# A change to a kernel

A Trainium2 kernel in Tile for eight cores. Each change is traced through the code before it is run; then its result is given, and at the end why.

## The inputs

From the reference program:

~~~python
kernel_name = 'mk_flamingo_gated_d1_seqx_r8_b3ad37'
~~~

The reference program's inputs, by name, type and shape, before any split over the cores:

~~~text
x: bfloat16 [4, 256, 256]
ctx_1024: bfloat16 [4, 256, 128]
g_xattn: bfloat16 [1]
g_ffn: bfloat16 [1]
L0_xattn_in_proj_w: bfloat16 [256, 128]
L0_xattn_conv_w: bfloat16 [256, 4]
L0_xattn_conv_b: bfloat16 [256]
L0_xattn_x_proj_w: bfloat16 [40, 256]
L0_xattn_dt_proj_w: bfloat16 [256, 8]
L0_xattn_dt_proj_b: bfloat16 [256]
L0_xattn_A_log: bfloat16 [256, 16]
L0_xattn_D: bfloat16 [256]
L0_ffn_gate_w: bfloat16 [8, 256]
L0_ffn_shared_wg: bfloat16 [352, 256]
L0_ffn_shared_wu: bfloat16 [352, 256]
L0_ffn_shared_wd: bfloat16 [256, 352]
L0_ffn_exp_wg: bfloat16 [8, 176, 256]
L0_ffn_exp_wu: bfloat16 [8, 176, 256]
L0_ffn_exp_wd: bfloat16 [8, 256, 176]
~~~

## The kernel

This version passes the check below.

~~~python
import numpy as np
import ml_dtypes
from concourse import mybir
from concourse.libnrt import (
    TRN2_NUM_CORES_PER_NODE,
    PhysicalAddress,
    get_dma_mask_from_physical,
    logical_to_physical_core_id,
)
from concourse.kernels.custom_comms.operand import DstId, remote_transfer
ACT = mybir.ActivationFunctionType
ALU = mybir.AluOpType
F32 = mybir.dt.float32
BF16 = mybir.dt.bfloat16
F32R = mybir.dt.float32r
POOL = mybir.EngineType.Pool
GROUPS = [list(range(8))]
ARMS = 4 * TRN2_NUM_CORES_PER_NODE
ALL = ("core_a", "core_b", "hbm")
BATCH = ("core_a", "core_b")
CUTS = ((0, 32), (32, 80), (80, 128))
FE, FS, FP = 176, 44, 224
FH = FP // 2
NE, NT = FE // 16, FP // 16
WG, WU, WD, WQ = 0, 1, 4 * NT, 6 * NT
WSLOT = 16 * WQ
FG = ((0, 4), (4, 8), (8, 11), (11, 14))
def input_shard_spec():
    return {
        "x": (BATCH, "hbm", None),
        "ctx_1024": (BATCH, None, None),
        "L0_xattn_dt_proj_w": ("hbm", None),
        "L0_xattn_dt_proj_b": ("hbm",),
        "L0_xattn_A_log": ("hbm", None),
            "L0_ffn_shared_wg": (ALL, None),
        "L0_ffn_shared_wu": (ALL, None),
        "L0_ffn_shared_wd": (ALL, None),
        "L0_ffn_exp_wg": (ALL, None, None),
        "L0_ffn_exp_wu": (ALL, None, None),
        "L0_ffn_exp_wd": (None, ALL, None),
    }
def _core(arm, rank):
    lg = arm.logical - arm.logical % 8 + rank
    return logical_to_physical_core_id(lg, arm.node_id_4 & 1, trn_type="TRN2")
def _engines(src, dst, n, taken=0):
    free = get_dma_mask_from_physical(src, dst) & ~taken
    mine = [e for e in range(16) if free >> e & 1][:n]
    assert len(mine) == n
    return sum(1 << e for e in mine)
def _send(arm, rank, engines, sem, src, dst):
    pa = PhysicalAddress.from_phys(_core(arm, rank))
    return remote_transfer(
        dst_ids=[DstId(rid=pa.rid, pnc=pa.pnc)],
        dma_engine_mask=engines,
        remote_sem=sem,
        src=src,
        dst=dst,
    )
def _constants():
    p = np.arange(128)
    m8 = (p[:, None] % 8 == np.arange(8)[None, :]).astype(np.float32)
    g16 = (p[:, None] // 8 == np.arange(16)[None, :]).astype(np.float32)
    return np.concatenate([m8, g16], axis=1).astype(ml_dtypes.bfloat16)
def kernel(tc, ins, outs):
    nc = tc.nc
    engines = {
        mybir.EngineType.PE,
        mybir.EngineType.Activation,
        mybir.EngineType.DVE,
        mybir.EngineType.Pool,
        mybir.EngineType.SP,
    }
    with tc.sbuf_pool(name="sb", bufs=1) as sb, tc.psum_pool(name="ps", bufs=1) as ps:
        with tc.manual_schedule(engines=engines):
            _kernel(tc, nc, ins, outs[0], sb, ps)
def _kernel(tc, nc, ins, out, sb, ps):
    x, ctx = ins["x"], ins["ctx_1024"]
    const_d = nc.inline_tensor(_constants(), name="kconst")
    def T(shape, dt, name, **k):
        return sb.tile(shape, dt, name=name, **k)
    def bank(tag, name, shape, dt=F32, bufs=None):
        return ps.tile(shape, dt, name=name, tag=tag, bufs=bufs)
    V, S, G, P = nc.vector, nc.scalar, nc.gpsimd, nc.tensor
    cw = T([128, 2, 4], BF16, "cw")
    win = T([128, 2, 128], BF16, "win")
    ctxn = T([128, 2, 128], BF16, "ctxn")
    xr = T([128, 256], BF16, "xr")
    xp = T([40, 256], BF16, "xp")
    dtw = T([128, 8], BF16, "dtw")
    cst = T([128, 24], BF16, "cst")
    sel = T([128, 16, 128], BF16, "sel")
    nw = [T([FH, 2, 256], BF16, f"nw{i}") for i in range(2)]
    nde = T([32, 8, FE], BF16, "nde")
    nds = T([32, 8, FP - FE], BF16, "nds")
    dmy = T([128, 256], BF16, "dmy")
    V.memset(dmy[:].bitcast(F32), 0.0)
    V.memset(nds[:, :, FS:], 0.0)
    for i in range(2):
        V.memset(nw[i][96:FH, 1, :].bitcast(F32), 0.0)
    alog = T([128, 16], BF16, "alog")
    gw = T([8, 256], BF16, "gw")
    cb = T([128, 2], BF16, "cb")
    dtb = T([128, 1], BF16, "dtb")
    gg = T([128, 2], BF16, "gg")
    dvec = T([128, 2], BF16, "dvec")
    nc.sync.dma_start(out=cw[:], in_=ins["L0_xattn_conv_w"].rearrange("(p a) k -> p a k", a=2))
    S.dma_start(out=win[:], in_=ins["L0_xattn_in_proj_w"].rearrange("(p a) d -> p a d", a=2))
    nc.sync.dma_start(out=ctxn[:], in_=ctx[0].rearrange("(p a) d -> p a d", a=2))
    nc.sync.dma_start(out=dtw[:], in_=ins["L0_xattn_dt_proj_w"][:, :])
    nc.sync.dma_start(out=xp[:], in_=ins["L0_xattn_x_proj_w"][:, :])
    for i, k in enumerate("gu"):
        we = ins[f"L0_ffn_exp_w{k}"][0]
        nc.sync.dma_start(out=nw[i][:, 0, :], in_=we[0:FH, :])
        nc.sync.dma_start(out=nw[i][0 : FE - FH, 1, :], in_=we[FH:FE, :])
        nc.sync.dma_start(out=nw[i][FE - FH : FE - FH + FS, 1, :], in_=ins[f"L0_ffn_shared_w{k}"][:, :])
        if not i:
            nc.sync.dma_start(out=xr[:], in_=x[0])
    nc.sync.dma_start(out=cst[:], in_=const_d[:, :])
    nc.sync.dma_start(out=nde[:], in_=ins["L0_ffn_exp_wd"].rearrange("r d f -> d r f"))
    nc.sync.dma_start(out=nds[:, :, 0:FS], in_=ins["L0_ffn_shared_wd"].rearrange("d (r f) -> d r f", r=8))
    nc.sync.dma_start(out=gw[:], in_=ins["L0_ffn_gate_w"][:, :])
    S.preload_act_table_set("silu_and_others")
    m8 = cst[:, 0:8]
    g16 = cst[:, 8:24]
    def warm(n, dst, first=True):
        for _ in range(n):
            P.matmul(dst, lhsT=dmy[:, 0:128], rhs=dmy[:, 0 : dst.shape[-1]], start=first, stop=first, skip_group_check=not first)
    ident = T([128, 128], BF16, "ident")
    G.memset(ident[:].bitcast(F32), 0.0)
    G.affine_select(
        out=ident[:], in_=ident[:], pattern=[[-1, 128]], compare_op=ALU.not_equal, fill=1.0, base=0, channel_multiplier=1
    )
    G.dma_start(out=cb[:], in_=ins["L0_xattn_conv_b"].rearrange("(p a) -> p a", a=2))
    G.dma_start(out=gg[:, 0:1], in_=ins["g_xattn"][:].partition_broadcast(128))
    G.dma_start(out=gg[:, 1:2], in_=ins["g_ffn"][:].partition_broadcast(128))
    G.dma_start(out=dtb[:], in_=ins["L0_xattn_dt_proj_b"].rearrange("(p o) -> p o", o=1))
    G.dma_start(out=alog[:], in_=ins["L0_xattn_A_log"][:, :])
    G.dma_start(out=dvec[:], in_=ins["L0_xattn_D"].rearrange("(p a) -> p a", a=2))
    ihb = T([128, 2, 128], BF16, "ihb")
    G.memset(ihb[:].bitcast(F32), 0.0)
    for arm in tc.SwitchCoreId([POOL], n=ARMS):
        h = arm.logical % 2
        for c in range(2):
            G.affine_select(
                out=ihb[:, c, :],
                in_=ihb[:, c, :],
                pattern=[[-1, 128]],
                compare_op=ALU.not_equal,
                fill=1.0,
                base=c - 128 * h,
                channel_multiplier=2,
            )
    ones = T([128, 1], F32, "ones")
    V.memset(ones[:], 1.0)
    nhalf = T([128, 1], F32, "nhalf")
    V.memset(nhalf[:], -0.5)
    epsc = T([128, 1], F32, "epsc")
    V.memset(epsc[:], 1e-5)
    ebase = T([128, 2], F32, "ebase")
    V.memset(ebase[:], float(np.exp(-1.0)))
    ebig = T([128, 16], F32, "ebig")
    V.memset(ebig[:], float(np.exp(1.0)))
    g16f = T([128, 16], F32, "g16f")
    io8 = T([128, 8], F32, "io8")
    dA = T([128, 16, 256], F32, "dA")
    V.memset(dA[:, :, 0:1], 0.0)
    mine = T([128, WSLOT], BF16, "mine")
    mq = mine[:].rearrange("p (i q) -> p i q", q=WQ)
    ctxT = T([128, 260], F32R, "ctxT")
    V.tensor_copy(out=ctxT[:, 0:4], in_=dmy[:, 0:4])
    every = T([128, 8, WSLOT], BF16, "every")
    yex = T([128, 2, 128], F32, "yex")
    fin = [T([hi - lo, 7, 256], BF16, f"fin{lo}") for lo, hi in CUTS]
    wb = bank("y", "wb", [128, 256])
    warm(10, wb[:])
    identf = T([128, 128], F32, "identf")
    V.tensor_copy(out=identf[:], in_=ident[:])
    centre = T([128, 2, 128], F32R, "centre")
    V.tensor_scalar(out=centre[:, 0, :], in0=ident[:], scalar1=-1.0 / 256, scalar2=None, op0=ALU.add)
    V.tensor_scalar(out=centre[:, 1, :], in0=ident[:], scalar1=0.0, scalar2=-1.0 / 256, op0=ALU.mult, op1=ALU.add)
    identr = T([128, 128], F32R, "identr")
    V.tensor_copy(out=identr[:], in_=ident[:])
    wdg = T([128, 2, 4, 128], BF16, "wdg")
    for c, lo, hi in ((0, 0, 2), (0, 2, 4), (1, 0, 4)):
        V.tensor_tensor(
            out=wdg[:, c, lo:hi],
            in0=ident[:].unsqueeze(1).to_broadcast([128, hi - lo, 128]),
            in1=cw[:, c, lo:hi].unsqueeze(2).to_broadcast([128, hi - lo, 128]),
            op=ALU.mult,
        )
    wT = T([128, 2, 512], F32R, "wT")
    ih = T([128, 2, 128], F32R, "ih")
    dD = T([128, 2, 128], F32R, "dD")
    ctp = bank("m", "ctp", [128, 256], BF16, 2)
    wps = [bank("a", f"wp{c}", [128, 512], bufs=2) for c in range(2)]
    for i in range(2):
        P.matmul(
            wps[0][:, 256 * i : 256 * i + 256],
            lhsT=win[:, 0, :],
            rhs=wdg[:, 0, 2 * i : 2 * i + 2].rearrange("p k e -> p (k e)"),
            start=True,
            stop=True,
        )
    for a in range(2):
        P.transpose(out=ctp[:, a * 128 : (a + 1) * 128], in_=ctxn[:, a, :], identity=ident[:])
    P.matmul(wps[1][:], lhsT=win[:, 1, :], rhs=wdg[:, 1].rearrange("p k e -> p (k e)"), start=True, stop=True)
    zst = T([128, 6], F32, "zst")
    zmv = T([128, 2], F32, "zmv")
    zrs = T([128, 1], F32, "zrs")
    znm = T([128, 1], F32, "znm")
    zmr = T([128, 1], F32, "zmr")
    zve = T([128, 1], F32, "zve")
    zd = T([128, 128], F32R, "zd")
    zs = T([128, 256], F32R, "zs")
    tg = T([128, 2], F32, "tg")
    u = T([128, 2, 256], F32R, "u")
    dtT = T([8, 128], BF16, "dtT")
    bcw = T([128, 2, 2, 16, 8], F32R, "bcw")
    w2 = T([128, 2, 128], F32R, "w2")
    xpe = xp[:].rearrange("r (p a) -> r a p", a=2)
    def conv(c):
        xc = bank("b", f"xc{c}", [128, 256], bufs=3)
        for k in range(4):
            P.matmul(xc[:], lhsT=wT[:, c, k * 128 : (k + 1) * 128], rhs=ctxT[:, 1 + k : 257 + k], start=k == 0, stop=k == 3)
        S.activation(out=u[:, c, :], in_=xc[:], func=ACT.Silu, bias=cb[:, c : c + 1])
    V.tensor_copy(
        out=ctxT[:, 4:260].rearrange("q (p a) -> q a p", a=2), in_=ctp[:].rearrange("q (a p) -> q a p", a=2)
    )
    for i in range(2):
        S.copy(out=wT[:, 0, 256 * i : 256 * i + 256], in_=wps[0][:, 256 * i : 256 * i + 256])
    for i in range(2):
        S.copy(out=wT[:, 1, 256 * i : 256 * i + 256], in_=wps[1][:, 256 * i : 256 * i + 256])
    S.activation(out=tg[:], in_=gg[:], func=ACT.Tanh)
    V.tensor_copy(out=ih[:], in_=ihb[:])
    conv(0)
    dtp = bank("m", "dtp", [8, 128], BF16, 2)
    P.transpose(out=dtp[:], in_=dtw[:], identity=ident[:])
    V.tensor_copy(out=dtT[:], in_=dtp[:])
    conv(1)
    S.preload_act_table_set("softplus")
    G.tensor_copy(
        out=sel[:].rearrange("e j (n i) -> e j n i", i=8),
        in_=ident[:].rearrange("e (j i) -> e j i", i=8).unsqueeze(2).to_broadcast([128, 16, 16, 8]),
    )
    w2p = bank("m", "w2p", [128, 2, 128], F32, 2)
    for c in range(2):
        P.matmul(w2p[:, c, :], lhsT=xpe[0:8, c, :], rhs=dtT[:], start=True, stop=True)
    xpt = bank("m", "xpt", [128, 2, 40], BF16, 2)
    for c in range(2):
        P.transpose(out=xpt[:, c, :], in_=xpe[:, c, :], identity=ident[0:40, 0:40])
    V.bn_stats(out=zst[:], in_=xr[:])
    V.tensor_scalar(out=zd[:], in0=identf[:], scalar1=tg[:, 0:1], scalar2=None, op0=ALU.mult)
    V.bn_aggr(out=zmv[:], in_=zst[:])
    V.tensor_copy(out=w2[:], in_=w2p[:])
    V.tensor_scalar(out=zve[:], in0=zmv[:, 1:2], scalar1=1e-5, scalar2=None, op0=ALU.add)
    dtf = T([128, 1], F32, "dtf")
    V.tensor_copy(out=dtf[:], in_=dtb[:])
    V.tensor_copy(out=g16f[:], in_=g16)
    for c in range(2):
        V.tensor_copy(
            out=bcw[:, c].rearrange("p w n i -> p (w n) i"), in_=xpt[:, c, 8:40].unsqueeze(2).to_broadcast([128, 32, 8])
        )
    wtps = []
    def turn(i):
        wtp = bank("a", f"wtp{i}", [128, 2, 2, FH], BF16, 2)
        wtps.append(wtp)
        for k in range(2):
            for a in range(2):
                P.transpose(out=wtp[:, k, a, :], in_=nw[i][:, a, k * 128 : (k + 1) * 128], identity=ident[0:FH, 0:FH])
    turn(0)
    def keep(i, copy):
        src = wtps[i][:].rearrange("p k a f -> p k (a f)")
        for o, n, lo, hi in ((2 * NE * i, NE, 0, FE), (4 * NE + 6 * i, 3, FE, FP)):
            copy(
                out=mq[:, :, o : o + 2 * n].rearrange("p i (k j) -> p k i j", k=2),
                in_=src[:, :, lo:hi].rearrange("p k (i j) -> p k i j", j=n),
            )
    aexp = T([128, 16], F32, "aexp")
    G.tensor_tensor(out=aexp[:], in0=ebig[:], in1=alog[:], op=ALU.pow)
    am = T([128, 16, 8], F32, "am")
    G.tensor_tensor(
        out=am[:],
        in0=aexp[:].unsqueeze(2).to_broadcast([128, 16, 8]),
        in1=m8.unsqueeze(1).to_broadcast([128, 16, 8]),
        op=ALU.mult,
    )
    dvf = T([128, 2], F32, "dvf")
    dp = bank("b", "dp", [128, 256], bufs=3)
    uo = bank("b", "uo", [128, 256], bufs=3)
    for c in range(2):
        P.matmul(dp[:], lhsT=w2[:, c, :], rhs=u[:, c, :], start=c == 0, stop=c == 1)
    for c in range(2):
        P.matmul(uo[:], lhsT=ih[:, c, :], rhs=u[:, c, :], start=c == 0, stop=c == 1)
    bcr = T([128, 2, 256], BF16, "bcr")
    bps = [bank("m", f"bp{w}", [128, 256], F32, 2) for w in range(2)]
    for w in range(2):
        for c in range(2):
            P.matmul(
                bps[w][:], lhsT=bcw[:, c, w].rearrange("p n i -> p (n i)"), rhs=u[:, c, :], start=c == 0, stop=c == 1
            )
    turn(1)
    arp = bank("y", "arp", [128, 16])
    P.matmul(arp[:], lhsT=am[:].rearrange("p n i -> p (n i)"), rhs=g16f[:], start=True, stop=True)
    uob = T([128, 256], BF16, "uob")
    delta = T([128, 256], BF16, "delta")
    arep = T([128, 16], F32, "arep")
    S.activation(out=delta[:], in_=dp[:], func=ACT.Softplus, bias=dtf[:])
    S.preload_act_table_set("exp_and_others")
    V.tensor_copy(out=uob[:], in_=uo[:])
    keep(0, V.tensor_copy)
    G.tensor_tensor(out=zrs[:], in0=zve[:], in1=nhalf[:], op=ALU.pow)
    G.tensor_tensor(out=znm[:], in0=zmv[:, 0:1], in1=zrs[:], op=ALU.mult)
    G.tensor_scalar(out=zmr[:], in0=znm[:], scalar1=-1.0, scalar2=None, op0=ALU.mult)
    G.tensor_copy(out=dvf[:], in_=dvec[:])
    for c in range(2):
        G.tensor_scalar(out=dD[:, c, :], in0=ihb[:, c, :], scalar1=dvf[:, c : c + 1], scalar2=None, op0=ALU.mult)
    du = T([128, 256], BF16, "du")
    V.tensor_tensor(out=du[:], in0=uob[:], in1=delta[:], op=ALU.mult)
    V.tensor_copy(out=bcr[:, 0, :], in_=bps[0][:])
    V.tensor_scalar(out=arep[:], in0=arp[:], scalar1=-1.0, scalar2=None, op0=ALU.mult)
    keep(1, V.tensor_copy)
    def gather_weights():
        with tc.collective(replica_groups=GROUPS, shared_outs=[every[:]], sems=1, stream="w") as cc:
            inc = cc.remote_dma_broadcast_einops(every[:], mine[:], remote_sem=cc.sems[0], repeat="R p f -> S p R f")
            cc.wait_inc(cc.sems[0], inc, acquire=[every[:]])
    dus = T([128, 16, 256], BF16, "dus")
    dbu = T([128, 16, 256], BF16, "dbu")
    hs = T([128, 16, 256], BF16, "hs")
    hc = T([128, 16, 256], BF16, "hc")
    groups = [[0], [1], [2]] + [[j, j + 1] for j in range(3, 15, 2)] + [[15]]
    NG = len(groups)
    on_dve = {0, 1}
    c_pool = {5, 6}
    drs, urs = {}, {}
    def js_of(g):
        return slice(groups[g][0], groups[g][-1] + 1)
    def flat(t, g):
        return t[:, js_of(g), :].rearrange("p j l -> p (j l)")
    def spread(tag, dst, src, g, bufs):
        dst[g] = bank(tag, f"{tag}r{g}", [128, len(groups[g]), 256], bufs=bufs)
        for i, j in enumerate(groups[g]):
            P.matmul(dst[g][:, i, :], lhsT=sel[:, j, :], rhs=src[:], start=True, stop=True)
    def drep(g):
        spread("a", drs, delta, g, 2)
    def urep(g):
        spread("b", urs, du, g, 3)
    def decay(g):
        for i, j in enumerate(groups[g]):
            S.activation(out=dA[:, j, 1:256], in_=drs[g][:, i, 1:256], func=ACT.Exp, scale=arep[:, j : j + 1])
    def bmul(g):
        brep = bcr[:, 0:1, :].to_broadcast([128, len(groups[g]), 256])
        if g in on_dve:
            V.tensor_tensor(out=dbu[:, js_of(g), :], in0=urs[g][:], in1=brep, op=ALU.mult)
        else:
            S.copy(out=dus[:, js_of(g), :], in_=urs[g][:])
            G.tensor_tensor(out=dbu[:, js_of(g), :], in0=dus[:, js_of(g), :], in1=brep, op=ALU.mult)
    def scan(g):
        V.tensor_tensor_scan(
            out=flat(hs, g), data0=flat(dA, g), data1=flat(dbu, g), initial=0.0, op0=ALU.mult, op1=ALU.add
        )
    def cmul(g):
        e = G if g in c_pool else V
        e.tensor_tensor(
            out=hc[:, js_of(g), :],
            in0=hs[:, js_of(g), :],
            in1=bcr[:, 1:2, :].to_broadcast([128, len(groups[g]), 256]),
            op=ALU.mult,
        )
    def ysum(g):
        for j in groups[g]:
            for t in range(2):
                P.matmul(
                    yT[:, t, 8 * j : 8 * j + 8],
                    lhsT=hc[:, j, t * 128 : (t + 1) * 128],
                    rhs=m8,
                    start=False,
                    stop=g == NG - 1,
                    skip_group_check=True,
                )
    zg = T([128, 256], F32, "zg")
    gT = T([128, 2, 8], F32R, "gT")
    gT0 = T([128, 2, 8], F32R, "gT0")
    tails = {g: [] for g in range(NG)}
    for g in (0, 1, 2, 3, 4, 5, 7, 8, 6):
        tails[min(g + 2 + 2 * (g in c_pool), NG - 1)].append(g)
    drep(0)
    decay(0)
    drep(1)
    decay(1)
    S.copy(out=bcr[:, 1, :], in_=bps[1][:])
    urep(0)
    urep(1)
    urep(2)
    bmul(0)
    bmul(1)
    bmul(2)
    for g in range(NG):
        if g + 2 < NG:
            drep(g + 2)
        if g + 3 < NG:
            urep(g + 3)
        if g:
            if g + 2 < NG:
                decay(g + 2)
            if g + 3 < NG:
                bmul(g + 3)
        else:
            bmul(3)
            decay(2)
        scan(g)
        if g == 1:
            wtd = bank("m", "wtd", [128, NT, 32], BF16, 2)
            for j in range(NT):
                src, n, o = (nde, NE, j) if j < NE else (nds, 3, j - NE)
                P.transpose(
                    out=wtd[:, j, :],
                    in_=src[:].rearrange("d r (i j) -> d (r i) j", j=n)[:, :, o],
                    identity=ident[0:32, 0:32],
                )
            S.copy(
                out=mq[:, :, WD:WQ].rearrange("p i (j e) -> p i j e", e=2),
                in_=wtd[:].rearrange("p j (i e) -> p i j e", e=2),
            )
        if g == 2:
            gather_weights()
        if g == 4:
            G.iota(io8[:], pattern=[[1, 8]], base=0, channel_multiplier=0, allow_small_or_imprecise_dtypes=True)
        if g == 3:
            gtp = bank("m", "gtp", [128, 2, 8], BF16, 2)
            for k in range(2):
                P.transpose(out=gtp[:, k, :], in_=gw[:, k * 128 : (k + 1) * 128], identity=ident[0:8, 0:8])
            S.copy(out=gT0[:], in_=gtp[:])
        if g == 5:
            gtc = bank("m", "gtc", [128, 2, 8], F32, 2)
            for k in range(2):
                for q in range(2):
                    P.matmul(
                        gtc[:, k, :],
                        lhsT=centre[:, 0 if q == k else 1, :],
                        rhs=gT0[:, q, :],
                        start=k == 0 and q == 0,
                        stop=k == 1 and q == 1,
                        skip_group_check=True,
                    )
        if g == 6:
            S.copy(out=gT[:], in_=gtc[:])
        if g == 7:
            S.preload_act_table_set("silu_and_others")
            S.activation(out=zs[:], in_=xr[:], func=ACT.Silu, scale=zrs[:], bias=zmr[:])
        if g and g - 1 not in c_pool:
            cmul(g - 1)
        if g - 1 in c_pool:
            cmul(g - 1)
        if g == 1:
            yT = bank("y", "yT", [128, 2, 128])
            for t in range(2):
                for c in range(2):
                    P.matmul(
                        yT[:, t, :],
                        lhsT=u[:, c, t * 128 : (t + 1) * 128],
                        rhs=dD[:, c, :],
                        start=t == 0 and c == 0,
                        stop=False,
                        skip_group_check=True,
                    )
        for q in tails[g]:
            if q == 8:
                ztp = bank("m", "ztp", [128, 256], F32, 2)
                for t in range(2):
                    ts = slice(t * 128, (t + 1) * 128)
                    P.matmul(ztp[:, ts], lhsT=zs[:, ts], rhs=zd[:], start=True, stop=True)
                S.copy(out=zg[:], in_=ztp[:])
            ysum(q)
        if 0 < g < NG - 1:
            warm(2 if g < 5 else 5 if g < 8 else 12, yT[:].rearrange("p t e -> p (t e)"), False)
    cmul(NG - 1)
    ysum(NG - 1)
    S.preload_act_table_set("abs_reciprocal_sqrt_and_small")
    yg = T([128, 2, 128], F32, "yg")
    V.tensor_tensor(out=yg[:], in0=yT[:], in1=zg[:].rearrange("p (t e) -> p t e", t=2), op=ALU.mult)
    wb2 = bank("a", "wb2", [128, 256], bufs=2)
    warm(16, wb2[:])
    with tc.collective(replica_groups=GROUPS, shared_outs=[yex[:]], sems=1, stream="y") as cc:
        for arm in tc.SwitchCoreId([POOL], n=ARMS):
            r = arm.logical % 8
            sends, taken = [], 0
            for t in range(2):
                m = _engines(arm.pa.phys, _core(arm, r - r % 2 + t), 8, taken)
                taken |= m
                sends.append(_send(arm, r - r % 2 + t, m, cc.sems[0].sem, yg[:, t, :], yex[:, r % 2, :]))
            cc.remote_dma_fused(sends)
        cc.wait_inc(cc.sems[0], 16, acquire=[yex[:]])
    for i in range(len(CUTS)):
        G.memset(fin[i][:].rearrange("p a b -> p (a b)").bitcast(F32), 0.0)
    x1r = T([128, 256], F32R, "x1r")
    x1 = x1r[:].bitcast(F32)
    V.tensor_tensor(out=x1r[:], in0=xr[:], in1=yex[:].rearrange("p a b -> p (a b)"), op=ALU.add)
    fst = T([128, 6], F32, "fst")
    fmv = T([128, 2], F32, "fmv")
    frs = T([128, 1], F32, "frs")
    V.bn_stats(out=fst[:], in_=x1)
    V.bn_aggr(out=fmv[:], in_=fst[:])
    xTr = T([128, 2, 128], F32R, "xTr")
    xcp = bank("m", "xcp", [128, 2, 128], F32, 2)
    for k in range(2):
        P.matmul(xcp[:, k, :], lhsT=x1r[:, k * 128 : (k + 1) * 128], rhs=identr[:], start=True, stop=True)
    warm(4, wb2[:])
    S.copy(out=xTr[:], in_=xcp[:])
    S.activation(out=frs[:], in_=fmv[:, 1:2], func=ACT.Abs_reciprocal_sqrt, bias=epsc[:])
    S.preload_act_table_set("silu_and_others")
    lg = bank("m", "lg", [128, 8], F32, 2)
    for k in range(2):
        P.matmul(lg[:], lhsT=xTr[:, k, :], rhs=gT[:, k, :], start=k == 0, stop=k == 1)
    xc1 = T([128, 256], F32R, "xc1")
    V.tensor_scalar(out=xc1[:], in0=x1, scalar1=fmv[:, 0:1], scalar2=None, op0=ALU.subtract)
    dr = T([128, 128], F32R, "dr")
    V.tensor_scalar(out=dr[:], in0=identf[:], scalar1=frs[:], scalar2=None, op0=ALU.mult)
    xT = T([128, 2, 128], BF16, "xT")
    xtps = [bank("b", f"xtp{k}", [128, 128], F32, 3) for k in range(2)]
    for k in range(2):
        P.matmul(xtps[k][:], lhsT=xc1[:, k * 128 : (k + 1) * 128], rhs=dr[:], start=True, stop=True)
    lgs = T([128, 8], F32, "lgs")
    top = T([128, 8], F32, "top")
    idx = T([128, 8], mybir.dt.uint32, "idx")
    V.tensor_scalar(out=lgs[:], in0=lg[:], scalar1=frs[:], scalar2=17.4, op0=ALU.mult, op1=ALU.min)
    V.max(out=top[:], in_=lgs[:])
    warm(3, wb2[:])
    V.tensor_copy(out=xT[:, 0, :], in_=xtps[0][:])
    V.max_index(out=idx[:], in_max=top[:], in_values=lgs[:])
    V.tensor_copy(out=xT[:, 1, :], in_=xtps[1][:])
    sg = T([128, NT, 128], BF16, "sg")
    hu = T([128, NT, 128], BF16, "hu")
    gps, ups = {}, {}
    ev = every[:].rearrange("p r (i q) -> p (r i) q", q=WQ)
    def half_up(c, o):
        lo, hi = FG[c]
        if o == WG:
            dst = gps[c] = bank("a", f"gp{c}", [128, hi - lo, 128], bufs=2)
        else:
            dst = ups[c] = bank("b", f"up{c}", [128, hi - lo, 128], bufs=3)
        order = [(k, j) for k in range(2) for j in range(lo, hi)] if (c, o) == (0, WG) else [
            (k, j) for j in range(lo, hi) for k in range(2)
        ]
        for n, (k, j) in enumerate(order):
            q = o * 2 * NE + k * NE + j if j < NE else 4 * NE + 6 * o + 3 * k + j - NE
            P.matmul(
                dst[:, j - lo, :],
                lhsT=ev[:, :, q],
                rhs=xT[:, k, :],
                start=n == 0,
                stop=n == len(order) - 1,
                skip_group_check=True,
            )
    def silu(c):
        lo, hi = FG[c]
        S.activation(out=sg[:, lo:hi, :], in_=gps[c][:], func=ACT.Silu)
    def hmul(c):
        lo, hi = FG[c]
        V.tensor_tensor(out=hu[:, lo:hi, :], in0=ups[c][:], in1=sg[:, lo:hi, :], op=ALU.mult)
    wrep = T([128, 128], BF16, "wrep")
    def wmul(c, e=V):
        lo, hi = FG[c]
        e.tensor_tensor(
            out=hu[:, lo:hi, :],
            in0=hu[:, lo:hi, :],
            in1=wrep[:].unsqueeze(1).to_broadcast([128, hi - lo, 128]),
            op=ALU.mult,
        )
    fo = bank("y", "fo", [128, 256])
    def down(c):
        lo, hi = FG[c]
        for j in range(lo, hi):
            P.matmul(
                fo[:],
                lhsT=hu[:, j, :],
                rhs=ev[:, :, WD + 2 * j : WD + 2 * j + 2],
                start=j == 0,
                stop=j == FG[2][1] - 1,
            )
    half_up(0, WG)
    half_up(0, WU)
    silu(0)
    half_up(1, WG)
    half_up(1, WU)
    silu(1)
    es = T([128, 2], F32, "es")
    G.tensor_tensor(out=es[:], in0=ebase[:], in1=top[:, 0:2], op=ALU.pow)
    idf = T([128, 2], F32, "idf")
    V.tensor_copy(out=idf[:], in_=idx[:, 0:2])
    hit = T([128, 2, 8], F32, "hit")
    sco = T([128, 2], F32, "sco")
    V.tensor_scalar(out=hit[:, 0, :], in0=io8[:], scalar1=idf[:, 0:1], scalar2=2.5, op0=ALU.is_equal, op1=ALU.mult)
    V.tensor_scalar(out=hit[:, 1, :], in0=io8[:], scalar1=idf[:, 1:2], scalar2=2.5, op0=ALU.is_equal, op1=ALU.mult)
    V.tensor_scalar(out=es[:], in0=es[:], scalar1=1.0, scalar2=None, op0=ALU.add)
    V.reciprocal(out=sco[:], in_=es[:])
    den = T([128, 1], F32, "den")
    rden = T([128, 1], F32, "rden")
    wt0 = T([128, 8], F32, "wt0")
    wt1 = T([128, 8], F32, "wt1")
    wt = T([128, 8, 16], BF16, "wt")
    V.tensor_scalar(out=den[:], in0=sco[:, 0:1], scalar1=sco[:, 1:2], scalar2=1e-20, op0=ALU.add, op1=ALU.add)
    V.tensor_scalar(out=wt0[:], in0=hit[:, 0, :], scalar1=sco[:, 0:1], scalar2=None, op0=ALU.mult)
    V.reciprocal(out=rden[:], in_=den[:])
    V.scalar_tensor_tensor(out=wt1[:], in0=hit[:, 1, :], scalar=sco[:, 1:2], in1=wt0[:], op0=ALU.mult, op1=ALU.add)
    V.tensor_scalar(
        out=wt[:], in0=wt1[:].unsqueeze(2).to_broadcast([128, 8, 16]), scalar1=rden[:], scalar2=None, op0=ALU.mult
    )
    hmul(0)
    wr = bank("m", "wr", [128, 128], F32, 2)
    P.matmul(wr[:], lhsT=wt[:].rearrange("p e i -> p (e i)"), rhs=ident[:], start=True, stop=True)
    S.copy(out=wrep[:], in_=wr[:])
    half_up(2, WG)
    half_up(2, WU)
    half_up(3, WG)
    half_up(3, WU)
    silu(2)
    silu(3)
    hmul(1)
    wmul(0, G)
    wmul(1)
    hmul(2)
    hmul(3)
    wmul(2)
    down(0)
    down(1)
    down(3)
    down(2)
    res = T([128, 256], BF16, "res")
    V.scalar_tensor_tensor(out=res[:], in0=fo[:], scalar=tg[:, 1:2], in1=x1, op0=ALU.mult, op1=ALU.add)
    rows = out[:, :, :].flatten_outer_dims()
    nc.sync.dma_start(out=rows[0:128, :], in_=res[:])
    with tc.collective(replica_groups=GROUPS, shared_outs=[f[:] for f in fin], sems=len(CUTS), stream="z") as cc:
        for arm in tc.SwitchCoreId([POOL], n=ARMS):
            r = arm.logical % 8
            if r == 0:
                cc.wait_entry_barrier(synchronizes=[f[:] for f in fin])
                for i, (lo, hi) in enumerate(CUTS):
                    cc.wait_inc(cc.sems[i], 56, acquire=[fin[i][:]])
            else:
                m = _engines(arm.pa.phys, _core(arm, 0), 8)
                for i, (lo, hi) in enumerate(CUTS):
                    src = res[lo:hi, :]
                    cc.remote_dma_fused([_send(arm, 0, m, cc.sems[i].sem, src, fin[i][:, r - 1, :])])
    for i, (lo, hi) in enumerate(CUTS):
        nc.sync.dma_start(out=rows[128:1024, :].rearrange("(r p) d -> p r d", p=128)[lo:hi], in_=fin[i][:])
~~~

## The check

Each version is built for the chip and then run in the instruction-level simulator with its race detector on. The run must end, and the outputs must be finite and agree with the reference within bounds. A version can fail by a data race, a semaphore race, a deadlock, NaN or inf, wrong values, a read of memory that it has not written, or a refusal by the build. The simulator fills memory that was never written with NaN and refuses most reads of bytes that still belong to an earlier tile. Tile gives a tile its slot at its first write; tiles of one tag take their slots in the order in which the code first writes them, while other ready work may be reordered; a deadlock over slots is found when the kernel is built.

## Change 1, to the kernel above

~~~diff
--- before.py
+++ after.py
@@ -131,10 +131,10 @@
         out=ident[:], in_=ident[:], pattern=[[-1, 128]], compare_op=ALU.not_equal, fill=1.0, base=0, channel_multiplier=1
     )
     G.dma_start(out=cb[:], in_=ins["L0_xattn_conv_b"].rearrange("(p a) -> p a", a=2))
+    G.dma_start(out=alog[:], in_=ins["L0_xattn_A_log"][:, :])
     G.dma_start(out=gg[:, 0:1], in_=ins["g_xattn"][:].partition_broadcast(128))
     G.dma_start(out=gg[:, 1:2], in_=ins["g_ffn"][:].partition_broadcast(128))
     G.dma_start(out=dtb[:], in_=ins["L0_xattn_dt_proj_b"].rearrange("(p o) -> p o", o=1))
-    G.dma_start(out=alog[:], in_=ins["L0_xattn_A_log"][:, :])
     G.dma_start(out=dvec[:], in_=ins["L0_xattn_D"].rearrange("(p a) -> p a", a=2))
     ihb = T([128, 2, 128], BF16, "ihb")
     G.memset(ihb[:].bitcast(F32), 0.0)
@@ -180,6 +180,10 @@
     V.tensor_scalar(out=centre[:, 1, :], in0=ident[:], scalar1=0.0, scalar2=-1.0 / 256, op0=ALU.mult, op1=ALU.add)
     identr = T([128, 128], F32R, "identr")
     V.tensor_copy(out=identr[:], in_=ident[:])
+    V.tensor_copy(
+        out=sel[:, 0:8].rearrange("e j (n i) -> e j n i", i=8),
+        in_=ident[:, 0:64].rearrange("e (j i) -> e j i", i=8).unsqueeze(2).to_broadcast([128, 8, 16, 8]),
+    )
     wdg = T([128, 2, 4, 128], BF16, "wdg")
     for c, lo, hi in ((0, 0, 2), (0, 2, 4), (1, 0, 4)):
         V.tensor_tensor(
@@ -231,6 +235,10 @@
     for i in range(2):
         S.copy(out=wT[:, 1, 256 * i : 256 * i + 256], in_=wps[1][:, 256 * i : 256 * i + 256])
     S.activation(out=tg[:], in_=gg[:], func=ACT.Tanh)
+    V.tensor_copy(
+        out=sel[:, 8:16].rearrange("e j (n i) -> e j n i", i=8),
+        in_=ident[:, 64:128].rearrange("e (j i) -> e j i", i=8).unsqueeze(2).to_broadcast([128, 8, 16, 8]),
+    )
     V.tensor_copy(out=ih[:], in_=ihb[:])
     conv(0)
     dtp = bank("m", "dtp", [8, 128], BF16, 2)
@@ -238,10 +246,6 @@
     V.tensor_copy(out=dtT[:], in_=dtp[:])
     conv(1)
     S.preload_act_table_set("softplus")
-    G.tensor_copy(
-        out=sel[:].rearrange("e j (n i) -> e j n i", i=8),
-        in_=ident[:].rearrange("e (j i) -> e j i", i=8).unsqueeze(2).to_broadcast([128, 16, 16, 8]),
-    )
     w2p = bank("m", "w2p", [128, 2, 128], F32, 2)
     for c in range(2):
         P.matmul(w2p[:, c, :], lhsT=xpe[0:8, c, :], rhs=dtT[:], start=True, stop=True)
@@ -255,7 +259,6 @@
     V.tensor_scalar(out=zve[:], in0=zmv[:, 1:2], scalar1=1e-5, scalar2=None, op0=ALU.add)
     dtf = T([128, 1], F32, "dtf")
     V.tensor_copy(out=dtf[:], in_=dtb[:])
-    V.tensor_copy(out=g16f[:], in_=g16)
     for c in range(2):
         V.tensor_copy(
             out=bcw[:, c].rearrange("p w n i -> p (w n) i"), in_=xpt[:, c, 8:40].unsqueeze(2).to_broadcast([128, 32, 8])
@@ -308,9 +311,7 @@
     S.preload_act_table_set("exp_and_others")
     V.tensor_copy(out=uob[:], in_=uo[:])
     keep(0, V.tensor_copy)
-    G.tensor_tensor(out=zrs[:], in0=zve[:], in1=nhalf[:], op=ALU.pow)
-    G.tensor_tensor(out=znm[:], in0=zmv[:, 0:1], in1=zrs[:], op=ALU.mult)
-    G.tensor_scalar(out=zmr[:], in0=znm[:], scalar1=-1.0, scalar2=None, op0=ALU.mult)
+    V.tensor_copy(out=g16f[:], in_=g16)
     G.tensor_copy(out=dvf[:], in_=dvec[:])
     for c in range(2):
         G.tensor_scalar(out=dD[:, c, :], in0=ihb[:, c, :], scalar1=dvf[:, c : c + 1], scalar2=None, op0=ALU.mult)
@@ -329,7 +330,7 @@
     hc = T([128, 16, 256], BF16, "hc")
     groups = [[0], [1], [2]] + [[j, j + 1] for j in range(3, 15, 2)] + [[15]]
     NG = len(groups)
-    on_dve = {0, 1}
+    on_dve = {0, 1, 2}
     c_pool = {5, 6}
     drs, urs = {}, {}
     def js_of(g):
@@ -387,13 +388,11 @@
     decay(0)
     drep(1)
     decay(1)
-    S.copy(out=bcr[:, 1, :], in_=bps[1][:])
     urep(0)
     urep(1)
     urep(2)
     bmul(0)
     bmul(1)
-    bmul(2)
     for g in range(NG):
         if g + 2 < NG:
             drep(g + 2)
@@ -407,6 +406,7 @@
         else:
             bmul(3)
             decay(2)
+            S.copy(out=bcr[:, 1, :], in_=bps[1][:])
         scan(g)
         if g == 1:
             wtd = bank("m", "wtd", [128, NT, 32], BF16, 2)
@@ -424,6 +424,9 @@
         if g == 2:
             gather_weights()
         if g == 4:
+            G.tensor_tensor(out=zrs[:], in0=zve[:], in1=nhalf[:], op=ALU.pow)
+            G.tensor_tensor(out=znm[:], in0=zmv[:, 0:1], in1=zrs[:], op=ALU.mult)
+            G.tensor_scalar(out=zmr[:], in0=znm[:], scalar1=-1.0, scalar2=None, op0=ALU.mult)
             G.iota(io8[:], pattern=[[1, 8]], base=0, channel_multiplier=0, allow_small_or_imprecise_dtypes=True)
         if g == 3:
             gtp = bank("m", "gtp", [128, 2, 8], BF16, 2)
@@ -447,7 +450,11 @@
         if g == 7:
             S.preload_act_table_set("silu_and_others")
             S.activation(out=zs[:], in_=xr[:], func=ACT.Silu, scale=zrs[:], bias=zmr[:])
-        if g and g - 1 not in c_pool:
+        if g == 1:
+            bmul(2)
+        if g == 2:
+            cmul(0)
+        if g > 1 and g - 1 not in c_pool:
             cmul(g - 1)
         if g - 1 in c_pool:
             cmul(g - 1)
~~~

### Trace

1. Hunks in order.
 - The `alog` load moves up the Pool queue.
 - A DVE copy writes `sel[:, 0:8]` after `identr`.
 - A DVE copy writes `sel[:, 8:16]` before `ih`.
 - The Pool `sel` copy is removed.
 - `V.tensor_copy(out=g16f[:], in_=g16)` leaves its place after `dtf`.
 - Three Pool instructions (`zrs`, `znm`, `zmr`) leave the place after `keep(0, ...)`, and the `g16f` copy lands there.
 - `on_dve` gains 2.
 - The ACT copy of `bcr[:, 1, :]` (reads `bps[1]`, tag "m") and `bmul(2)` (reads `urs[2]`, tag "b") leave the pre-loop block.
 - The `bcr` copy goes to g == 0 after `decay(2)`.
 - `zrs`, `znm` and `zmr` go to g == 4.
 - `bmul(2)` goes to g == 1 and `cmul(0)` to g == 2.

2. `alog`. The new place is still ahead of its reader, `G.tensor_tensor(out=aexp[:], in0=ebig[:], in1=alog[:], op=ALU.pow)`. Source and destination are unchanged. The generated wait on the load's completion covers the read.

3. `sel`. Do the two copies cover what the one copy covered? `sel[:, 0:8]` viewed as `e j n i` is [128, 8, 16, 8]. `ident[:, 0:64]` split by 8 is [128, 8, 8], broadcast to [128, 8, 16, 8]. The second copy takes columns 64:128 for j 8..15. Together j runs 0..15 with the same values. `ident` is written on Pool by the memset and `affine_select` before both copies, and `identf` already reads it on DVE. The first reader of `sel` is `drep(0)`, `lhsT=sel[:, j, :]` with j = 0, and the last j is 15 at g = 6 (`drep(8)`). Both halves are written earlier in the text, so all 16 slices are covered.

4. `g16f`. Who writes it before its first read? It is created by `g16f = T([128, 16], F32, "g16f")`, with no memset after it; the neighbouring memsets name `ebig`, `dA`, `ones`, `nhalf`, `epsc` and `ebase`. Its only writer is `V.tensor_copy(out=g16f[:], in_=g16)`. Its only reader is `P.matmul(arp[:], lhsT=am[:].rearrange("p n i -> p (n i)"), rhs=g16f[:], start=True, stop=True)`.

5. The text order after the change, around that reader:
 - `turn(1)`
 - `arp = bank("y", "arp", [128, 16])`
 - the matmul into `arp`
 - `uob`, `delta` and `arep` are created
 - the Softplus activation and the table preload
 - `V.tensor_copy(out=uob[:], in_=uo[:])`
 - `keep(0, V.tensor_copy)`
 - `V.tensor_copy(out=g16f[:], in_=g16)`
 
 The diff does not move the matmul; its lines lie outside every hunk. So the reader is traced first and the writer afterwards.

6. Could the late write still reach the matmul? Dependencies come from each tile's access history as instructions are traced. At the matmul the history of `g16f` is empty, so no read-after-write wait exists. When the copy is traced, it becomes a write after a read and must wait for the matmul. The order thus runs the wrong way on every schedule: the matmul reads 128 x 16 fp32 values that nothing has written. Under `manual_schedule` no line reorders the pair. A slot is taken at first write, so at the read `g16f` has not even a slot of its own by that rule. No cycle arises, because the matmul waits on `am` and on bank "y" only, and the copy waits on the matmul.

7. What follows downstream? Those bytes are NaN fill. `arp` sums `am` times `g16f` over 128 partitions, so it would turn NaN; `arep` takes it at scale -1, and every `decay` uses `scale=arep[:, j : j + 1]`. The unwritten read precedes any NaN in a result.

8. `zrs`, `znm`, `zmr`. Inputs `zve` and `zmv` are DVE results from before the scans, and `nhalf` is a memset. The only reader outside these three is the `zs` Silu at g == 7, after g == 4. The g == 4 block precedes it in the text. These are small SBUF tiles and legal on Pool, so this move closes.

9. Tag "b", 3 slots: xc0, xc1, dp, uo, ur0, ur1, ur2, ur3, ur4, ur5. Does the late `bmul(2)` block a slot?
 - g = 0: `urep(3)` takes ur0's slot, freed by `bmul(0)` on DVE before the loop.
 - g = 1: `urep(4)` takes ur1's slot, freed by `bmul(1)`. Then `scan(1)`, then `bmul(2)`.
 - g = 2: even if `urep(5)` takes ur2's slot, that is freed by `bmul(2)`, which sits on DVE after `scan(1)`.
 
 `scan(1)` needs `decay(1)` and `bmul(1)`, both before the loop, so no cycle forms. In the middle, g = 4: `urep(7)` takes ur4's slot, freed by `bmul(4)`'s ACT copy at g = 1. Last, g = 5: `urep(8)` takes ur5's, freed at g = 2.

10. `bmul(2)` with 2 in `on_dve` runs `V.tensor_tensor` with `urs[2]` from PSUM and `bcr[:, 0:1]` from SBUF: one PSUM input, as allowed. It writes `dbu[:, 2:3]` before `scan(2)` reads it at g = 2.

11. `bcr[:, 1, :]` is now copied at g = 0. Its first reader is `cmul(0)` at g = 2, then `cmul(1)` there. Tag "m", 2 slots: bp0, bp1, wtd, gtp. `wtd` at g = 1 takes bp0's slot after the DVE copy; `gtp` at g = 3 takes bp1's after this ACT copy. ACT reaches the copy after `decay(2)`, which needs only `drep(2)` and `arep`. No loop of waits.

12. `cmul`. g = 1 skips it; g = 2 runs `cmul(0)`, then `cmul(1)` through `g > 1`. `tails[2]` holds 0, and `ysum(0)` follows `cmul(0)` in the same trip. g = 6 and 7 use the `c_pool` branch for 5 and 6. The last, `cmul(8)`, is after the loop. Each group is multiplied exactly once.

13. Weighing. Every other move keeps its writer ahead of its reader and frees its slots. The `g16f` move alone puts the sole writer behind the sole reader, certain on every schedule. The forecast is a read of never-written memory at the `arp` matmul, met before the NaN it would spread. If the builder catches the unwritten tile itself, the fault is the same read.

Verdict before the run: it reads memory that it has not written, or goes out of bounds (chance of passing: 3 in 100).

### Result

The version read memory that it had not written, or went out of bounds.

~~~text
concourse.bass_interp.WorkerFailure: Worker process crashed during simulation: 1 (exit code 1), 2 (exit code 1), 3 (exit code 1), 4 (exit code 1), 5 (exit code 1), 6 (exit code 1), 7 (exit code 1), 8 (exit code 1)
Worker 1 raised RuntimeError: Attempt to read data for sbuf tensor g16f_3238 (id: 32) accessed memory that's uninitialized
(The other workers' errors are in this exception's `raised`, and on stderr.)
~~~

## Trying a fix

Steps 4 to 6 of the trace found this fault. The message's sbuf tensor g16f_3238 is `g16f`, reported uninitialized by worker 1 and by the other crashed workers: its only writer stands behind the matmul into `arp`. A repair has to supply that write earlier, on DVE, before the matmul.

~~~diff
--- before.py
+++ after.py
@@ -304,4 +304,5 @@
     turn(1)
     arp = bank("y", "arp", [128, 16])
+    V.tensor_copy(out=g16f[:], in_=g16)
     P.matmul(arp[:], lhsT=am[:].rearrange("p n i -> p (n i)"), rhs=g16f[:], start=True, stop=True)
     uob = T([128, 256], BF16, "uob")
@@ -312,5 +313,4 @@
     V.tensor_copy(out=uob[:], in_=uo[:])
     keep(0, V.tensor_copy)
-    V.tensor_copy(out=g16f[:], in_=g16)
     G.tensor_copy(out=dvf[:], in_=dvec[:])
     for c in range(2):
~~~

The DVE copy of `g16f` now stands directly before its only reader, so the matmul into `arp` waits for it. The copy needs only `cst`, loaded long before, so no cycle arises. No tile is added. The remaining risk is a second fault among the other moves, such as the late `bmul(2)` or the `bcr` copy, which the early crash may have hidden; their writers and slots come out right in the code. Chance of passing: 92 in 100.

The patched version passed the check.

The run confirms that an earlier write of `g16f` cures the fault in the simulator; the patched version was not run on a chip. It gives up placing that copy after `keep(0, V.tensor_copy)`; its old place after `dtf` would also do. "by worker 1 and by the other crashed workers" is false: the printed message gives `g16f_3238` for worker 1 only. Nor does the repair have to be "on DVE": the write must be issued before the matmul, and DVE is only where the copy already ran. The other moves passed together, none tested alone.

## Why change 1 failed

The deciding rule is in the generated dependencies, which follow the order in which the code issues accesses: a write traced after a read cannot feed it. Before the change the copy after `dtf` stood ahead of the matmul, so the matmul waited for it.

A chip would be harmed too: the matmul would take whatever bytes lay there as the group selector, and `arep` scales every `decay`. This was not run.

The trace in hindsight. The forecast was right. Step 6 decided it, and steps 4 and 5 supply the sole writer, the sole reader and their order.

Three counts in the trace are off by one, because `groups` has ten entries (`NG` is 10, and group 9 is `[15]`). Step 3 puts the last j of `sel` at g = 6 in `drep(8)`, but `drep(8)` reads j 13 and 14, and j = 15 is read by `drep(9)` at g = 7. Step 9 calls `urep(8)` at g = 5 the last, but `urep(9)` follows at g = 6 and takes the slot of ur6, freed by the ACT copy of `bmul(6)` at g = 3. Step 12 names `cmul(8)` as the one after the loop, but `cmul(8)` runs at g = 9 and `cmul(9)` comes after the loop. None of these changes a conclusion or touches the forecast.

Step 7's NaN is not shown, since the read stopped the simulation first. The remark in step 6 about `g16f` having no slot is not tested by the message. The trace named no second fault, and the run of the patched version showed none. The other moves remain in the patched version, so its pass supports the conclusions of steps 2, 3 and 8 to 12 for the simulator, taken together.

To carry over. When a change moves the write of a tile later in the code, find every reader that needs the value written, including those outside the diff, and check that each is still issued after the write. Generated dependencies order a late write after the read and do not supply the missing value.
